# A change to a kernel

A Trainium2 kernel in raw Bass. Each change is traced through the code before it is run; then its result is given, and at the end why.

## The inputs

From the reference program:

~~~python
kernel_name = 'mk_flamingo_gated_d1_seqx_r4_3ad7b4'
~~~

The reference program's inputs, by name, type and shape:

~~~text
x: float32 [32, 100, 256]
ctx_1024: float32 [32, 361, 256]
mask_BxSxS2_bf1: bool [32, 100, 361]
g_xattn: float32 [1]
g_ffn: float32 [1]
L0_xattn_Wq: float32 [256, 256]
L0_xattn_bq: float32 [256]
L0_xattn_Wk: float32 [256, 256]
L0_xattn_bk: float32 [256]
L0_xattn_Wv: float32 [256, 256]
L0_xattn_bv: float32 [256]
L0_xattn_Wo: float32 [256, 256]
L0_xattn_bo: float32 [256]
L0_ffn_q_w: float32 [1024, 256]
L0_ffn_k_w: float32 [1024, 256]
L0_ffn_v_w: float32 [64, 256, 128]
L0_ffn_o_w: float32 [64, 128, 256]
L0_ffn_sel_v_w: float32 [64, 256]
L0_ffn_sel_o_w: float32 [64, 256]
L0_ffn_route_scale: float32 [1]
~~~

## The kernel

This version passes the check below. Parts that the changes do not touch are left out, as marked.

~~~python
from contextlib import ExitStack
import concourse.bass as bass
from concourse import mybir
F32 = mybir.dt.float32
F16 = mybir.dt.float16
U8 = mybir.dt.uint8
ALU = mybir.AluOpType
ACT = mybir.ActivationFunctionType
AX = mybir.AxisListType.X
NB, SQ, SK, D = 32, 100, 361, 256
T = NB * SQ
P = 128
NT = T // P
DC = D // P
XH, XD = 16, 16
XG = P // XD
KC = 3
CLOSE = 4
HEAD = (0, 2, 4, 6, 1, 3, 5, 7, 8, 10, 12, 14, 9, 11, 13, 15)
KW = -(-SK // KC)
SKP = KC * KW
KL = SK - (KC - 1) * KW
H, E, PD = 8, 8, 128
HE = H * E
WS = 64.0
EPS = 1e-5
BIG = 3.4028234663852886e38
NW = 400
NC = T // NW
def at_least(eng, sem, value):
    if not isinstance(value, int) or value > 0:
        eng.wait_ge(sem, value)
def pass_wait(eng, passed):
    eng.sem_inc(passed, 1)
class Batch:
    def __init__(self, n, par, half):
        self.n, self.par, self.half = n, par, half
    def next(self):
        return Batch(self.n + 1, 1 - self.par, self.half + self.par)
    def before(self):
        return Batch(self.n - 1, 1 - self.par, self.half - (1 - self.par))
def fixed(n):
    return Batch(n, n % 2, n // 2)
# ... lines 44 to 58 stand in the diff
    def sbuf(self, name, shape, dt=F32):
        return self.ctx.enter_context(self.nc.sbuf_tensor(name, shape, dt))
    def psum(self, name, shape):
        return self.ctx.enter_context(self.nc.psum_tensor(name, shape, F32))
    def sem(self, name):
        return self.ctx.enter_context(self.nc.semaphore(name))
    def sems(self, name, n):
        return [self.sem(f"{name}_{i}") for i in range(n)]
def rstd_steps(dve, mv, std, rstd, half, s_step, s_std, base):
    var = mv[:, :, 1]
    dve.tensor_scalar(var, var, EPS, None, ALU.add).then_inc(s_step, 1)
    dve.wait_ge(s_std, 1)
    dve.reciprocal(rstd[:, :], std[:, :]).then_inc(s_step, 1)
    dve.wait_ge(s_step, base + 2)
    dve.tensor_tensor(half[:, :], rstd[:, :], rstd[:, :], ALU.mult).then_inc(s_step, 1)
    dve.wait_ge(s_step, base + 3)
    dve.tensor_tensor(half[:, :], half[:, :], var, ALU.mult).then_inc(s_step, 1)
    dve.wait_ge(s_step, base + 4)
    dve.tensor_scalar(half[:, :], half[:, :], -0.5, 1.5, ALU.mult, ALU.add).then_inc(s_step, 1)
    dve.wait_ge(s_step, base + 5)
    dve.tensor_tensor(rstd[:, :], rstd[:, :], half[:, :], ALU.mult).then_inc(s_step, 1)
    dve.wait_ge(s_step, base + 6)
def stage_queries(nc, k, cross, x, g_xattn, g_ffn, wq_t, bq, ctx_t, weights, biases, q_parts):
    with ExitStack() as ctx:
        m = Store(nc, ctx)
        xt = m.sbuf("q_x", [P, NT, D])
        xn = m.sbuf("q_xn", [P, 2, D])
        xnt = m.sbuf("q_xnt", [P, DC, T])
        wq = m.sbuf("q_wq", [P, DC, D])
        bqc = m.sbuf("q_bq", [P, DC])
        st = m.sbuf("q_st", [P, NT, 6])
        mv = m.sbuf("q_mv", [P, NT, 2])
        std, rstd, half = (m.sbuf(n, [P, NT]) for n in ("q_std", "q_rstd", "q_half"))
# ... lines 92 to 104 left out
        with nc.Block() as block:
            @block.sync
            def _(sp):
# ... lines 108 to 134 left out
            def _(pool):
# ... lines 136 to 161 left out
            def _(dve):
# ... lines 163 to 186 left out
            def _(act):
                act.wait_ge(s_g, 32)
                act.activation(k.tanh_g[:, :], k.tanh_g[:, :], ACT.Tanh).then_inc(s_tanh, 1)
                act.wait_ge(s_step, 1)
                act.activation(std[:, :], mv[:, :, 1], ACT.Sqrt).then_inc(s_std, 1)
                for t in range(NT):
                    act.wait_ge(s_t, t + 1)
                    act.activation(xnt[:, :, t * P:(t + 1) * P],
                                   pt[:, t % 2, 0:DC * P].rearrange("p (c n) -> p c n", c=DC),
                                   ACT.Copy).then_inc(s_xnt, 1)
                act.wait_ge(s_w, 32)
                for n in range(DC * NC):
                    c, w = n % DC, n // DC
                    act.wait_ge(s_q, n + 1)
                    act.activation(qhi[:, c, w * NW:(w + 1) * NW], pq[:, n % 4, 0:NW],
                                   ACT.Identity, bias=bqc[:, c:c + 1]).then_inc(s_hi, 1)
            @block.tensor
            def _(pe):
                pe.wait_ge(s_id, 2)
                for t in range(NT):
                    pe.wait_ge(s_xn, t + 1)
                    at_least(pe, s_xnt, t - 1)
                    for c in range(DC):
                        last = pe.transpose(pt[:, t % 2, c * P:(c + 1) * P],
                                            xn[:, t % 2, c * P:(c + 1) * P], k.ident[:, :])
                    last.then_inc(s_t, 1)
                pe.wait_ge(s_w, 32)
                pe.wait_ge(s_xnt, NT)
                for n in range(DC * NC):
                    c, w = n % DC, n // DC
                    at_least(pe, s_lo, n - 3)
                    for kc in range(DC):
                        last = pe.matmul(pq[:, n % 4, 0:NW], wq[:, kc, c * P:(c + 1) * P],
                                         xnt[:, kc, w * NW:(w + 1) * NW],
# ... lines 221 to 227 stand in the diff
    def lagging(b, i, lag, work):
        if lag <= i < XH + lag:
# ... lines 230 to 235 stand in the diff
        whi, wlo, ctxb, ctxh, ctxl = cross.whi, cross.wlo, cross.ctxb, cross.ctxh, cross.ctxl
        qst, vz, ex = cross.qst, cross.vz, cross.ex
        ones = m.sbuf("c_ones", [P, P])
        bvb = m.sbuf("c_bvb", [P, DC, P])
        tgbo = m.sbuf("c_tgbo", [P, D])
        khi, klo = (m.sbuf(f"c_k{n}", [P, 2, DC, SK], F16) for n in ("hi", "lo"))
        kst = m.sbuf("c_kst", [P, 2, XH // 2, SK], F16)
        mraw = m.sbuf("c_mraw", [SQ, 2, SK], U8)
        mbias = m.sbuf("c_mbias", [SQ, 2, SK])
        xb = m.sbuf("c_xb", [SQ, 2, D])
        xbias = m.sbuf("c_xbias", [SQ, 2, D])
        x1b = big[0:SQ, :].rearrange("p (b d) -> p b d", d=D)
        st, smv = m.sbuf("c_st", [SQ, 6]), m.sbuf("c_smv", [SQ, 2])
        sm = m.sbuf("c_sm", [SQ, 4, SK])
        nmax = m.sbuf("c_nmax", [SQ, 4])
        ext = m.sbuf("c_ext", [KW, RING, KC * SQ])
        den = m.sbuf("c_den", [SQ, 2, XH])
        rden = m.sbuf("c_rden", [SQ, XH])
        rdx = m.sbuf("c_rdx", [SQ, XH, XD])
        rt = m.sbuf("c_rt", [P, DC * SQ])
        an = m.sbuf("c_an", [P, DC * SQ])
        p_s = m.psum("c_ps", [P, 2, 512])
        p_t = m.psum("c_pt", [P, 2, 512])
        p_a = m.psum("c_pa", [P, 2, 512])
        p_p = m.psum("c_pp", [P, 2, 512])
        s_one, s_bvb, s_bo, s_tg = (m.sem(f"c_s_{n}") for n in ("one", "bvb", "bo", "tg"))
        s_ctx, s_kwh, s_kwl, s_kst, s_qst, s_mask, s_x, s_st = (
            m.sems(f"c_s_{n}", 2) for n in ("ctx", "kwh", "kwl", "kst", "qst", "mask", "x", "st"))
        s_k, s_khi, s_klo, s_v, s_vz, s_mb, s_xb = (
            m.sem(f"c_s_{n}") for n in ("k", "khi", "klo", "v", "vz", "mb", "xb"))
        s_s, s_sm, s_ex, s_t, s_extd, s_exta, s_pv = (
            m.sem(f"c_s_{n}") for n in ("s", "sm", "ex", "tr", "extd", "exta", "pv"))
# ... lines 268 to 272 left out
        def wait_copy(eng, b, h):
            if h < 0:
                if is_first(b):
                    return
                b, h = b.before(), h + XH
            by_act = sum(j in ACT_COPIES for j in range(h + 1))
            if h in ACT_COPIES:
                eng.wait_ge(s_exta, len(ACT_COPIES) * b.n + by_act)
            else:
                eng.wait_ge(s_extd, (XH - len(ACT_COPIES)) * b.n + h + 1 - by_act)
        with nc.Block() as block:
            @block.sync
            def _(sp):
                def load_ctx(b):
                    at_least(sp, s_cl, b.n - 1)
                    sp.dma_start(ctxb[:, b.par, :, :],
                                 ctx_t[b.n, :, :].rearrange("(c p) s -> p c s", p=P)
                                 ).then_inc(s_ctx[b.par], 16)
                def load_queries(b):
                    at_least(sp, s_s, XH * (b.n - 1))
                    for ab in range(2):
                        for r in range(4):
                            row = 64 * ab + XD * r
                            src = q_parts[r // 2, :, bass.ds(b.n * SQ, SQ)].rearrange(
                                "(j a d) q -> a d j q", a=2, d=XD)
                            sp.dma_start(qst[row:row + XD, b.par, ab::2, :], src[ab]).then_inc(s_qst[b.par], 16)
                def load_rest(b):
                    at_least(sp, s_mb, b.n - 1)
                    pass_wait(sp, s_pass_sp)
                    sp.dma_start(mraw[:, b.par, :], mask[b.n, :, :]).then_inc(s_mask[b.par], 16)
                    at_least(sp, s_xb, b.n - 1)
                    sp.dma_start(xb[:, b.par, :], x[bass.ds(b.n * SQ, SQ), :]).then_inc(s_x[b.par], 16)
                def stack_keys(b):
                    for part, done, src, landed in ((0, s_khi, khi, s_kwh), (1, s_klo, klo, s_kwl)):
                        sp.wait_ge(done, DC * (b.n + 1))
                        sp.dma_start(k_parts[b.par, part, :, :].rearrange("(c p) s -> p c s", p=P),
                                     src[:, b.par, :, :]).then_inc(landed[b.par], 16)
                    at_least(sp, s_s, XH * (b.n - 1))
                    for part, landed in enumerate((s_kwh, s_kwl)):
                        sp.wait_ge(landed[b.par], 16 * (b.half + 1))
                        src = k_parts[b.par, part, :, :].rearrange("(j a d) s -> a d j s", a=2, d=XD)
                        for ab in range(2):
                            for r in (part, part + 2):
                                row = 64 * ab + XD * r
                                sp.dma_start(kst[row:row + XD, b.par, :, :], src[ab]
                                             ).then_inc(s_kst[b.par], 16)
                def store(b):
                    sp.wait_ge(s_x1, b.n + 1)
                    sp.dma_start(x1[bass.ds(b.n * SQ, SQ), :], x1b[:, b.n, :]).then_inc(s_st[b.par], 16)
                for par in range(2):
# ... lines 323 to 337 stand in the diff
                store(fixed(NB - 1))
                for par in range(2):
                    sp.wait_ge(s_st[par], 16 * NB // 2)
            @block.gpsimd
            def _(pool):
                def split(b):
                    pool.wait_ge(s_ctx[b.par], 16 * (b.half + 1))
                    at_least(pool, s_v, KC * (b.n - 1))
                    pass_wait(pool, s_pass_pool)
                    pool.tensor_copy(ctxh[:, b.par, :, :], ctxb[:, b.par, :, :]).then_inc(s_ch, 1)
                    pool.wait_ge(s_ch, b.n + 1)
                    pool.tensor_tensor(ctxl[:, b.par, :, :], ctxb[:, b.par, :, :], ctxh[:, b.par, :, :],
                                       ALU.subtract).then_inc(s_cl, 1)
                pool.sem_inc(s_ch, 2)
                pool.sem_inc(s_cl, 2)
                pool.wait_ge(s_tg, 1)
                def body(b):
                    pool.wait_ge(s_mask[b.par], 16 * (b.half + 1))
                    at_least(pool, s_sm, XH * (b.n - 1))
                    pass_wait(pool, s_pass_pool)
                    pool.tensor_scalar(mbias[:, b.par, :], mraw[:, b.par, :], BIG, -BIG,
                                       ALU.mult, ALU.add).then_inc(s_mb, 1)
                    pool.wait_ge(s_x[b.par], 16 * (b.half + 1))
# ... lines 361 to 368 stand in the diff
                dve.memset(ones[:, :], 1.0).then_inc(s_one, 1)
                dve.wait_ge(s_one, 1)
                for c in range(DC):
                    dve.tensor_scalar(bvb[:, c, :], ones[:, :], bvc[:, c:c + 1], None,
                                      ALU.mult).then_inc(s_bvb, 1)
                def key_lo(b, c):
                    dve.wait_ge(s_khi, DC * b.n + c + 1)
                    at_least(dve, s_kwl[b.par], 16 * b.half)
                    dve.scalar_tensor_tensor(out=klo[:, b.par, c, :], in0=p_p[:, c, 0:SK],
                                             scalar=bkc[:, c:c + 1], in1=khi[:, b.par, c, :],
                                             op0=ALU.add, op1=ALU.subtract).then_inc(s_klo, 1)
                def masked(b, h):
                    if h == 0:
                        dve.wait_ge(s_mb, b.n + 1)
                    dve.wait_ge(s_s, XH * b.n + h + 1)
                    at_least(dve, s_ex, XH * b.n + h - 3)
                    pass_wait(dve, s_pass_dve)
                    dve.tensor_tensor_reduce(
                        out=sm[:, h % 4, :], in0=p_s[0:SQ, h % 2, 0:SK], in1=mbias[:, b.par, :],
                        scale=-0.25 / WS, scalar=BIG, op0=ALU.add, op1=ALU.min,
                        accum_out=nmax[:, h % 4:h % 4 + 1]).then_inc(s_sm, 1)
                def copy_ext(b, h):
                    if h in ACT_COPIES:
                        return
                    dve.wait_ge(s_t, XH * b.n + h + 1)
                    at_least(dve, s_pv, XH * b.n + h + 1 - RING)
                    dve.tensor_copy(ext[:, h % RING, :], p_t[0:KW, h % 2, 0:KC * SQ]).then_inc(s_extd, 1)
                def rden_spread(b):
                    dve.wait_ge(s_ex, XH * (b.n + 1))
                    dve.reciprocal(rden[:, :], den[:, b.par, :]).then_inc(s_rd, 1)
                    dve.wait_ge(s_rd, b.n + 1)
                    at_least(dve, s_r, b.n)
                    dve.tensor_copy(rdx[:, :, :], rden[:, :].unsqueeze(2).broadcast_to([SQ, XH, XD])
                                    ).then_inc(s_rdx, 1)
                def normalize(b):
                    dve.wait_ge(s_pv, XH * (b.n + 1))
                    dve.wait_ge(s_rt, b.n + 1)
                    at_least(dve, s_o, b.n)
                    dve.tensor_tensor(an[:, :], p_a[:, b.par, 0:DC * SQ], rt[:, :], ALU.mult).then_inc(s_an, 1)
                def residual(b):
                    dve.wait_ge(s_o, b.n + 1)
                    dve.wait_ge(s_xb, b.n + 1)
                    dve.scalar_tensor_tensor(out=x1b[:, b.n, :], in0=p_a[0:SQ, b.par, 0:D],
                                             scalar=k.tanh_g[0:SQ, 0:1], in1=xbias[:, b.par, :],
                                             op0=ALU.mult, op1=ALU.add).then_inc(s_x1, 1)
                def moments(b):
                    dve.wait_ge(s_x1, b.n + 1)
                    at_least(dve, s_mv, b.n)
                    pass_wait(dve, s_pass_dve)
                    dve.bn_stats(st[:, :], x1b[:, b.n, :]).then_inc(s_bn, 1)
                def mean_var(b):
                    dve.wait_ge(s_bn, b.n + 1)
                    at_least(dve, s_kept, b.n)
                    pass_wait(dve, s_pass_dve)
                    dve.bn_aggr(smv[:, :], st[:, :]).then_inc(s_mv, 1)
# ... lines 424 to 431 stand in the diff
                def body(b):
# ... lines 433 to 456 stand in the diff
                moments(last)
                mean_var(last)
                keep(last)
            @block.scalar
            def _(act):
                def key_hi(b, c):
                    act.wait_ge(s_k, DC * b.n + c + 1)
                    at_least(act, s_kwh[b.par], 16 * b.half)
                    act.activation(khi[:, b.par, c, :], p_p[:, c, 0:SK], ACT.Identity,
                                   bias=bkc[:, c:c + 1]).then_inc(s_khi, 1)
                def values(b, c):
                    if c == 0:
                        at_least(act, s_pv, XH * (b.n - 1))
                    act.wait_ge(s_v, KC * b.n + c + 1)
                    rows = KW if c < KC - 1 else KL
                    act.activation(vz[0:rows, b.par, c, :, 0:3:2, :],
                                   p_p[0:rows, c % 2, 0:D].rearrange("p (j a d) -> p j a d", a=2, d=XD),
                                   ACT.Copy, scale=1.0 / WS).then_inc(s_vz, 1)
                def exp(b, h):
                    if h == 0:
                        at_least(act, s_rd, b.n - 1)
                    act.wait_ge(s_sm, XH * b.n + h + 1)
                    at_least(act, s_t, XH * b.n + h - 3)
                    act.activation(ex[:, h % 4, 0:SK], sm[:, h % 4, :], ACT.Exp, scale=-1.0,
                                   bias=nmax[:, h % 4:h % 4 + 1],
                                   accum_out=den[:, b.par, HEAD[h]:HEAD[h] + 1]).then_inc(s_ex, 1)
                def copy_rt(b):
                    act.wait_ge(s_r, b.n + 1)
                    at_least(act, s_an, b.n)
                    act.activation(rt[:, :], p_a[:, b.par, RT:RT + DC * SQ], ACT.Copy).then_inc(s_rt, 1)
                key_hi(fixed(0), 0)
# ... lines 488 to 493 stand in the diff
                    act.wait_ge(s_t, XH * b.n + h + 1)
                    at_least(act, s_pv, XH * b.n + h + 1 - RING)
                    act.activation(ext[:, h % RING, :], p_t[0:KW, h % 2, 0:KC * SQ], ACT.Copy
# ... lines 497 to 514 stand in the diff
                def keys(b, c, kc):
                    if kc == 0:
                        if c == 0:
                            pe.wait_ge(s_cl, b.n + 1)
                        at_least(pe, s_vz, KC * b.n - c)
                    for i, (w, x) in enumerate(((whi, ctxh), (whi, ctxl), (wlo, ctxh))):
                        last = pe.matmul(p_p[:, c, 0:SK], w[:, 0, kc, c * P:(c + 1) * P],
                                         x[:, b.par, kc, :], start=kc == 0 and i == 0,
                                         stop=kc == DC - 1 and i == 2)
                    if kc == DC - 1:
                        last.then_inc(s_k, 1)
                def values(b, c, kc):
                    if kc == 0:
                        if c == KC - 1:
                            pe.wait_ge(s_vz, KC * b.n + 1)
                        else:
                            pe.wait_ge(s_klo, DC * b.n + c + 1)
                    rows = KW if c < KC - 1 else KL
                    for i, (x, w) in enumerate(((ctxh, whi), (ctxh, wlo), (ctxl, whi))):
                        last = pe.matmul(p_p[0:rows, c % 2, 0:D], x[:, b.par, kc, c * KW:c * KW + rows],
                                         w[:, 1, kc, :], start=kc == 0 and i == 0,
                                         stop=kc == DC - 1 and i == 2)
                    if kc == DC - 1:
                        last.then_inc(s_v, 1)
                def scores(b, h):
                    if h == 0:
                        pe.wait_ge(s_kst[b.par], 128 * (b.half + 1))
                        pe.wait_ge(s_qst[b.par], 128 * (b.half + 1))
                    at_least(pe, s_sm, XH * b.n + h - 1)
                    pe.matmul(p_s[0:SQ, h % 2, 0:SK], qst[:, b.par, HEAD[h], :], kst[:, b.par, HEAD[h] // 2, :],
                              start=True, stop=True).then_inc(s_s, 1)
                def turn(b, h):
                    pe.wait_ge(s_ex, XH * b.n + h + 1)
# ... lines 548 to 553 left out
                    if h % CLOSE != CLOSE - 1:
                        return
                    first = h - CLOSE + 1
                    if first == 0:
                        pe.wait_ge(s_vz, KC * (b.n + 1))
                        at_least(pe, s_x1, b.n - 1)
                    mine = range(first, h + 1)
                    for by_act in (False, True):
                        copied = [n for n in mine if (n in ACT_COPIES) == by_act]
                        if copied:
                            wait_copy(pe, b, copied[-1])
                    for c in range(KC):
                        for n in range(first, h + 1):
                            head = HEAD[n]
                            row, col, odd = 32 * (head % XG // 2), SQ * (head // XG), head % 2
                            v = vz[:, b.par, c, head // 2, :, :].rearrange("p a d -> p (a d)")
                            last = pe.matmul(p_a[row:row + 32, b.par, col:col + SQ],
                                             v[:, XD * odd:XD * odd + 32],
                                             ext[:, n % RING, c * SQ:(c + 1) * SQ],
                                             start=odd == 0 and c == 0, stop=odd == 1 and c == KC - 1)
                            if c == KC - 1:
                                last.then_inc(s_pv, 1)
                def turn_rden(b):
                    pe.wait_ge(s_rdx, b.n + 1)
                    for c in range(DC):
                        src = rdx[:, c * XG:(c + 1) * XG, :].rearrange("p h d -> p (h d)")
                        last = pe.transpose(p_a[:, b.par, RT + c * SQ:RT + (c + 1) * SQ], src,
                                            k.ident[0:SQ, 0:SQ])
                    last.then_inc(s_r, 1)
                def project(b, c):
                    if c == 0:
                        pe.wait_ge(s_an, b.n + 1)
                    last = pe.matmul(p_a[0:SQ, b.par, 0:D], an[:, c * SQ:(c + 1) * SQ], wo[:, c, :],
# ... lines 587 to 612 stand in the diff
                        lagging(b, i, LAG_T, turn)
                        lagging(b, i, LAG_A, attend)
                batches(pe, body)
                last = fixed(NB - 1)
                for i in range(XH, XH + LAG_A):
                    lagging(last, i, LAG_T, turn)
                    lagging(last, i, LAG_A, attend)
                turn_rden(last)
                for c in range(DC):
                    project(last, c)
def stage_experts_in(nc, k, big, mv, sel_t, q_t, k_t, v_t, rs, qk_out, v_out):
    with ExitStack() as ctx:
        m = Store(nc, ctx)
        x1t = big[0:SQ, :].rearrange("p (b d) -> p b d", d=D)
        prob = big[:, 0:T].rearrange("p (g e) -> p g e", e=E)
        pick2 = big[:, T:2 * T].rearrange("p (g e) -> p g e", e=E)
        pick1 = k.gates[:, :].rearrange("p (g e) -> p g e", e=E)
        xhi, xlo = (m.sbuf(f"e_x{n}", [P, DC, T], F16) for n in ("hi", "lo"))
        std, rstd, half = (m.sbuf(n, [SQ, NB]) for n in ("e_std", "e_rstd", "e_half"))
        wst = m.sbuf("e_wst", [P, 2, DC, H * PD])
        sst = m.sbuf("e_sst", [P, DC, P])
        shi, slo = (m.sbuf(f"e_s{n}", [P, DC, P], F16) for n in ("hi", "lo"))
        qkhi, qklo = (m.sbuf(f"e_qk{n}", [P, DC, 2 * H * PD], F16) for n in ("hi", "lo"))
        vhi, vlo = (m.sbuf(f"e_v{n}", [P, DC, HE * PD], F16) for n in ("hi", "lo"))
        out = m.sbuf("e_out", [P, 2 * T])
        qko = out[:, :].rearrange("p (u t) -> p u t", u=2)
        vout = out[:, :].rearrange("p (t a d) -> p t a d", a=2, d=PD)
        xn = out[0:SQ, 0:4 * D].rearrange("p (b d) -> p b d", d=D)
        order = m.sbuf("e_order", [P, E])
        rsb = m.sbuf("e_rs", [P, 1])
        m1, m2, top, tot = (m.sbuf(f"e_{n}", [P, NT * 2 * H]) for n in ("m1", "m2", "top", "tot"))
        acc = m.sbuf("e_acc", [P, 2, 2, PD])
# ... lines 645 to 661 left out
        def normalize(eng, b):
            return eng.tensor_scalar(xn[:, b % 4, :], x1t[:, b, :], mv[0:SQ, b, 0:1], rstd[:, b:b + 1],
                                     ALU.subtract, ALU.mult)
        def logit_tiles(t, lag=0):
            old = lambda t: (t - 1) * SQ // P if 1 <= t < NB else NT if t >= NB else 0
# ... lines 667 to 672 left out
        PARTS = NB // 8
        with nc.Block() as block:
            @block.sync
            def _(sp):
# ... lines 677 to 682 left out
                with sp.Fori(0, H) as i:
# ... lines 684 to 686 left out
                with sp.Fori(0, H // 2) as i:
# ... lines 688 to 699 left out
            def _(pool):
# ... lines 701 to 705 left out
                for b in range(3, NB, 4):
# ... lines 707 to 733 left out
                with pool.Fori(0, H // 2) as i:
                    for g in range(5):
                        pool.wait_ge(s_vst[g], 16 * i + 16)
                        pass_wait(pool, s_pass)
                        with pool.Fori(5 * g, 5 * g + 5) as t:
# ... lines 739 to 741 left out
            def _(dve):
# ... lines 743 to 748 left out
                for t in range(NB):
# ... lines 750 to 759 left out
                x_lo(NB - 2)
                x_lo(NB - 1)
# ... lines 762 to 831 left out
                with dve.Fori(0, H // 2) as i:
                    with dve.Fori(0, NT) as t:
# ... lines 834 to 836 left out
            def _(act):
# ... lines 838 to 845 left out
                for t in range(NB):
# ... lines 847 to 851 left out
                    if t >= NB // 2 and t % 2 == 0:
                        w, part = divmod((t - NB // 2) // 2, PARTS)
# ... lines 854 to 859 left out
                for n in (*logit_tiles(NB - 1), *logit_tiles(NB)):
                    probabilities(n)
                act.sem_inc(s_qe, QF)
                with act.Fori(0, H) as i:
# ... lines 864 to 878 left out
                with act.Fori(0, H // 2) as i:
                    with act.Fori(0, NT) as t:
# ... lines 881 to 883 left out
            def _(pe):
# ... lines 885 to 895 left out
                for t in range(NB):
# ... lines 897 to 907 left out
                for n in logit_tiles(NB):
                    logits(n)
                pe.wait_ge(s_p, NT)
                for part in range(2):
                    pe.wait_ge(s_wlo, 2 + part)
                    with pe.Fori(part * H, (part + 1) * H) as u:
# ... lines 914 to 936 left out
                with pe.Fori(0, H // 2) as i:
                    with pe.Fori(0, NT) as t:
                        unit(i, t, 0)
                        unit(i, t, 1)
def stage_attention_out(nc, k, x1, qk, v, o_w, y):
# ... lines 942 to 944 left out
    NGR = NB // GB
    TT = 3
    ACT_PAIRS = ((2,), (0, 3), (2,))
# ... lines 948 to 954 left out
        def __init__(self, h, j, place, last=False):
# ... lines 956 to 963 left out
    def attention_alone(eng, group, piece=lambda h, buf, jj: None):
        for jj in range(2):
            group(fixed(jj), ())
            piece(0, 0, 2 * jj)
            piece(0, 0, 2 * jj + 1)
        with eng.Fori(1, NGR // 2) as jj:
            group(Batch(2 * jj, 0, jj), ())
            group(Batch(2 * jj + 1, 1, jj), ())
    def heads(eng, group, tile, piece, rest, end=lambda x: None):
        def turns(h, buf, more, jj):
            for u in range(2):
# ... lines 975 to 980 left out
                else:
                    for p, x in enumerate(tiles):
                        tile(h, buf, x)
                        if not (isinstance(jj, int) and u == 0):
                            end(Tile(h, 2 * jj + u - 1, p))
        def head(h, buf, more):
# ... lines 987 to 989 left out
            with eng.Fori(0 if more else 1, NGR // 2) as jj:
# ... lines 991 to 996 left out
        with eng.Fori(0, H // 2 - 1) as i:
# ... lines 998 to 1001 left out
    with ExitStack() as ctx:
# ... lines 1003 to 1026 left out
        with nc.Block() as block:
            @block.sync
            def _(sp):
# ... lines 1030 to 1048 left out
                def groups(h, jj, last=False):
                    for u in range(2):
                        b = Batch(NGR * h + 2 * jj + u, u, NGR // 2 * h + jj)
                        if not (last and u == 1):
                            load_qk(b.next())
# ... lines 1054 to 1058 left out
                load_qk(fixed(0))
                load_qk(fixed(1))
                load_v(fixed(0))
                for jj in range(PIECES):
                    load_piece(0, jj)
                load_qk(fixed(2))
                load_v(fixed(1))
                load_x1(0)
                load_x1(1)
                with sp.Fori(1, NGR // 2) as jj:
                    groups(0, jj)
                    load_x1(jj + 1)
                with sp.Fori(1, H - 1) as h:
                    with sp.Fori(0, NGR // 2) as jj:
                        groups(h, jj)
                        weights(h, jj)
                with sp.Fori(0, NGR // 2 - 1) as jj:
# ... lines 1076 to 1086 left out
            def _(pool):
# ... lines 1088 to 1113 left out
            def _(dve):
# ... lines 1115 to 1128 left out
                def copy_ext(b):
# ... lines 1130 to 1136 left out
                def tile(h, buf, x):
                    dve.wait_ge(s_pool, 2 * (x.act + len(ACT_PAIRS[x.place])))
                    for r, q in enumerate(DVE_PAIRS[x.place]):
                        n = x.dve + r
                        dve.wait_ge(s_p, 4 * NT * h + 4 * x.t + q + 1)
                        for j, (into, chain, ahead) in enumerate(((main, s_main, 0),
                                                                  (side, s_side, DVE_AHEAD))):
                            if r > 0:
                                dve.wait_ge(chain, ahead + n)
# ... lines 1146 to 1149 left out
                def group(b, tiles):
                    maxima(b)
                    if not is_first(b):
                        copy_ext(b.before())
# ... lines 1154 to 1156 left out
                    if not is_first(b):
                        low(b.before(), place(b.before()))
# ... lines 1159 to 1168 left out
                def rest():
                    b = fixed(NB * H // GB - 1)
                    copy_ext(b)
# ... lines 1172 to 1179 left out
            def _(act):
# ... lines 1181 to 1194 left out
                def tile(h, buf, x):
                    for r, q in enumerate(ACT_PAIRS[x.place]):
                        act.wait_ge(s_p, 4 * NT * h + 4 * x.t + q + 1)
                        if r == 0:
                            before = len(ACT_PAIRS[-1 if x.last else (x.place - 1) % TT])
                            act.wait_ge(s_pool, POOL_AHEAD + 2 * (x.act - before))
# ... lines 1201 to 1204 left out
                def group(b, tiles):
# ... lines 1206 to 1208 left out
                    if not is_first(b):
                        high(b.before(), place(b.before()))
                    for one in tiles[1:]:
                        one()
                def piece(h, buf, jj):
                    act.wait_ge(s_w, 16 * (PIECES if isinstance(h, int) and h == 0 else PIECES * h + jj + 1))
# ... lines 1215 to 1218 left out
                def rest():
                    b = fixed(NB * H // GB - 1)
# ... lines 1221 to 1223 left out
            def _(pe):
# ... lines 1225 to 1248 left out
                def tile(h, buf, x):
# ... lines 1250 to 1254 left out
                    before = TT - 1 if x.place == 0 or x.last else x.place - 1
                    for q in range(4):
                        if q in ACT_PAIRS[before]:
                            left = len(ACT_PAIRS[before]) - 1 - ACT_PAIRS[before].index(q)
                            pe.wait_ge(s_av, 2 * (ACT_AHEAD + x.act - left))
                        else:
                            left = len(DVE_PAIRS[before]) - 1 - DVE_PAIRS[before].index(q)
# ... lines 1262 to 1268 left out
                def group(b, tiles):
                    scores(b)
                    if not is_first(b):
                        turn(b.before())
                    if tiles:
                        tiles[0]()
                    if not is_first(b):
                        attend(b.before())
                    for one in tiles[1:]:
                        one()
                def rest():
                    b = fixed(NB * H // GB - 1)
# ... lines 1281 to 1293 left out
def cross_inputs(nc, ctx):
# ... lines 1295 to 1302 left out
    c.qst = m.sbuf("c_qst", [P, 2, XH, SQ], F16)
    c.vz = m.sbuf("c_v", [KW, 2, KC, XH // 2, 3, XD])
    c.ex = m.sbuf("c_ex", [SQ, 4, SKP])
    return c
def flamingo(nc, x, ctx_t, mask, g_xattn, g_ffn, wq, bq, wk, bk, wv, bv, wo, bo, sel, qw, kw, vw, ow, rs, y):
    def scratch(name, shape, dt=F32):
        return nc.dram_tensor(name, shape, dt, kind="Internal").ap()
# ... lines 1310 to 1314 left out
    with ExitStack() as ctx:
        k = constants(nc, ctx)
        with ExitStack() as inner:
            m = Store(nc, inner)
            big = m.sbuf("big", [P, NB * D])
            mv = m.sbuf("x1_mv", [P, NB, 2])
# ... lines 1321 to 1326 left out
def kernel(**inputs):
# ... lines 1328 to 1356 left out
    args = [nc.dram_tensor(n, a.shape, mybir.dt.from_np(a.dtype), kind="ExternalInput").ap()
            for n, a in ins.items()]
    y = nc.dram_tensor("y", (T, D), F32, kind="ExternalOutput").ap()
    flamingo(nc, *args, y)
    r = run_bass_kernel_spmd(nc, [ins], core_ids=[0])
    return r.results[0]["y"].reshape(NB, SQ, D)
~~~

## The check

Each version is built for the chip and then run in the instruction-level simulator with its race detector on. The run must end, and the outputs must be finite and agree with the reference within bounds. A version can fail by a data race, a semaphore race, a deadlock, NaN or inf, wrong values, a read of memory that it has not written, or a refusal by the build. The simulator fills memory that was never written with NaN and refuses most reads of bytes that still belong to an earlier tile. The race detector takes semaphore waits and drains, with what follows from them, as order. Queue order serves between TensorE's matmuls and transposes, except in the row-tile case below; on another engine it does not order a compute instruction's write after an earlier compute instruction's read, whatever the distance. It also counts as data races, when nothing orders them, two engines on one PSUM bank and 32-partition quadrant, reads included; two matmuls from different row tiles of one tiling mode into one bank and quadrant; and two Pool instructions in which different Q7 cores both read or both write the same 16 partitions, the cores being counted from each operand's start partition. A wait on an engine's compute instruction covers its earlier compute instructions. Most reads of SBUF or PSUM bytes last written under another tensor's name are refused, padding included.

## Change 1, to the kernel above

~~~diff
--- before.py
+++ after.py
@@ -44,15 +44,21 @@
 def batches(eng, body):
     body(fixed(0))
     body(fixed(1))
-    with eng.Fori(1, NB // 2 - 1) as i:
+    with eng.Fori(1, NB // 2 - 2) as i:
         body(Batch(2 * i, 0, i))
         body(Batch(2 * i + 1, 1, i))
-    body(fixed(NB - 2))
-    body(fixed(NB - 1))
+    for n in range(NB - 4, NB):
+        body(fixed(n))
 def is_first(b):
     return isinstance(b.n, int) and b.n == 0
 def is_last(b):
     return isinstance(b.n, int) and b.n == NB - 1
+def later(b, n):
+    if isinstance(b.n, int) and b.n + n >= NB:
+        return None
+    for _ in range(n):
+        b = b.next()
+    return b
 class Store:
     def __init__(self, nc, ctx):
         self.nc, self.ctx = nc, ctx
@@ -221,7 +227,7 @@
                                          start=kc == 0, stop=kc == DC - 1)
                     last.then_inc(s_q, 1)
 def stage_cross(nc, k, cross, x, ctx_t, mask, q_parts, k_parts, big, mv, x1):
-    LAG_T, LAG_C, LAG_A = 3, 4, 5
+    LAG_T, LAG_C, LAG_E, LAG_A = 3, 4, 3, 5
     RING = 2 * CLOSE
     RT = 256
     ACT_COPIES = (1, 4, 7, 10, 13, 15)
@@ -230,6 +236,9 @@
             work(b, i - lag)
         elif i < lag and not is_first(b):
             work(b.before(), i - lag + XH)
+    def two_back(b, work):
+        if not is_first(b) and not is_first(b.before()):
+            work(b.before().before())
     with ExitStack() as ctx:
         m = Store(nc, ctx)
         wo, bkc, bvc, bor = cross.w[:, 2, :, :], cross.bkc, cross.bvc, cross.bor
@@ -323,15 +332,18 @@
                     sp.sem_inc(s_ctx[par], 16)
                 load_rest(fixed(0))
                 load_queries(fixed(0))
+                load_ctx(fixed(2))
                 stack_keys(fixed(0))
+                stack_keys(fixed(1))
                 def body(b):
                     if not is_last(b):
                         n = b.next()
                         load_queries(n)
                         load_rest(n)
-                        if not is_last(n):
-                            load_ctx(n.next())
-                        stack_keys(n)
+                    if later(b, 3):
+                        load_ctx(later(b, 3))
+                    if later(b, 2):
+                        stack_keys(later(b, 2))
                     if not is_first(b):
                         store(b.before())
                 batches(sp, body)
@@ -361,8 +373,9 @@
                     at_least(pool, s_x1, b.n - 1)
                     pool.tensor_tensor(xbias[:, b.par, :], xb[:, b.par, :], tgbo[0:SQ, :],
                                        ALU.add).then_inc(s_xb, 1)
-                    if not is_last(b) and not is_last(b.next()):
-                        split(b.next().next())
+                    if later(b, 3):
+                        split(later(b, 3))
+                split(fixed(2))
                 batches(pool, body)
             @block.vector
             def _(dve):
@@ -424,8 +437,9 @@
                 def keep(b):
                     dve.wait_ge(s_mv, b.n + 1)
                     dve.tensor_copy(mv[0:SQ, b.n, :], smv[:, :]).then_inc(s_kept, 1)
-                key_lo(fixed(0), 0)
-                key_lo(fixed(0), 1)
+                for n in range(2):
+                    for c in range(DC):
+                        key_lo(fixed(n), c)
                 dve.wait_ge(s_bo, 1)
                 dve.tensor_scalar(tgbo[:, :], p_a[:, 0, 0:D], k.tanh_g[:, 0:1], None,
                                   ALU.mult).then_inc(s_tg, 1)
@@ -433,24 +447,28 @@
                     for i in range(XH):
                         lagging(b, i, LAG_C, copy_ext)
                         masked(b, i)
-                        if i in (3, 5) and not is_last(b):
-                            key_lo(b.next(), i // 2 - 1)
+                        if i in (13, 15) and later(b, 2):
+                            key_lo(later(b, 2), (13, 15).index(i))
                         if i == 2 and not is_first(b):
                             rden_spread(b.before())
-                        if i == 7 and not is_first(b):
+                        if i == 9 and not is_first(b):
                             normalize(b.before())
-                        if i == 12 and not is_first(b):
-                            residual(b.before())
-                        if i == 13 and not is_first(b):
-                            moments(b.before())
-                        if i == 14 and not is_first(b):
-                            mean_var(b.before())
-                        if i == 15 and not is_first(b):
-                            keep(b.before())
+                        if i == 0:
+                            two_back(b, residual)
+                        if i == 1:
+                            two_back(b, moments)
+                        if i == 2:
+                            two_back(b, mean_var)
+                        if i == 3:
+                            two_back(b, keep)
                 batches(dve, body)
                 last = fixed(NB - 1)
+                residual(last.before())
+                moments(last.before())
                 for i in range(XH, XH + LAG_C):
                     lagging(last, i, LAG_C, copy_ext)
+                mean_var(last.before())
+                keep(last.before())
                 rden_spread(last)
                 normalize(last)
                 residual(last)
@@ -488,6 +506,8 @@
                 key_hi(fixed(0), 1)
                 for c in range(KC):
                     values(fixed(0), c)
+                key_hi(fixed(1), 0)
+                key_hi(fixed(1), 1)
                 def copy_ext(b, h):
                     if h not in ACT_COPIES:
                         return
@@ -497,18 +517,20 @@
                                    ).then_inc(s_exta, 1)
                 def body(b):
                     for i in range(XH):
-                        lagging(b, i, LAG_C, copy_ext)
-                        if i in (2, 4) and not is_last(b):
-                            key_hi(b.next(), i // 2 - 1)
-                        if i == 6 and not is_first(b):
+                        lagging(b, i, LAG_E, copy_ext)
+                        if i in (13, 15) and later(b, 2):
+                            key_hi(later(b, 2), (13, 15).index(i))
+                        if i == 8 and not is_first(b):
                             copy_rt(b.before())
+                        if i == 4 and not is_last(b):
+                            values(b.next(), 0)
                         exp(b, i)
-                        if i in (8, 10, 14) and not is_last(b):
-                            values(b.next(), (8, 10, 14).index(i))
+                        if i in (6, 10) and not is_last(b):
+                            values(b.next(), (4, 6, 10).index(i))
                 batches(act, body)
                 last = fixed(NB - 1)
-                for i in range(XH, XH + LAG_C):
-                    lagging(last, i, LAG_C, copy_ext)
+                for i in range(XH, XH + LAG_E):
+                    lagging(last, i, LAG_E, copy_ext)
                 copy_rt(last)
             @block.tensor
             def _(pe):
@@ -587,26 +609,31 @@
                                      start=c == 0, stop=c == DC - 1)
                     if c == DC - 1:
                         last.then_inc(s_o, 1)
+                def project_all(b):
+                    for c in range(DC):
+                        project(b, c)
                 for n in range(DC * DC):
                     keys(fixed(0), n // DC, n % DC)
                 for n in range(KC * DC):
                     values(fixed(0), n // DC, n % DC)
+                for n in range(DC * DC):
+                    keys(fixed(1), n // DC, n % DC)
                 pe.wait_ge(s_bvb, DC)
                 for c in range(DC):
                     pe.matmul(p_a[:, 0, 0:D], bvb[:, c, :], wo[:, c, :], start=c == 0, stop=False)
                 pe.matmul(p_a[:, 0, 0:D], ones[0:1, :], bor[:, :], start=False,
                           stop=True).then_inc(s_bo, 1)
                 pe.wait_ge(s_tg, 1)
-                ahead = {0: (keys, 0, 0), 1: (keys, 0, 1), 2: (keys, 1, 0), 3: (keys, 1, 1),
-                         6: (values, 0, 0), 7: (values, 0, 1), 8: (values, 1, 0), 9: (values, 1, 1),
-                         12: (values, 2, 0), 13: (values, 2, 1)}
-                behind = {5: (turn_rden,), 10: (project, 0), 11: (project, 1)}
+                ahead = {1: (1, values, 0, 0), 2: (1, values, 0, 1), 3: (1, values, 1, 0), 5: (1, values, 1, 1),
+                         7: (1, values, 2, 0), 9: (1, values, 2, 1),
+                         10: (2, keys, 0, 0), 11: (2, keys, 0, 1), 13: (2, keys, 1, 0), 14: (2, keys, 1, 1)}
+                behind = {6: (turn_rden,), 15: (project_all,)}
                 def body(b):
                     for i in range(XH):
                         scores(b, i)
-                        if i in ahead and not is_last(b):
-                            work, *args = ahead[i]
-                            work(b.next(), *args)
+                        if i in ahead and later(b, ahead[i][0]):
+                            n, work, *args = ahead[i]
+                            work(later(b, n), *args)
                         if i in behind and not is_first(b):
                             work, *args = behind[i]
                             work(b.before(), *args)
~~~

### Trace

1. The hunks, in order.
- `batches`: Fori covers i = 1..13 (batches 2..27), with 28..31 unrolled. `later(b, n)` is new.
- Constants: `LAG_E = 3` is new, for the ScalarE copies into `ext`; `two_back` is new.
- sync: `load_ctx` runs three batches ahead and `stack_keys` two; load_ctx(2) and stack_keys(1) enter the prologue. Touches ctxb, k_parts, kst, s_ctx, s_kwh, s_kwl, s_kst.
- gpsimd: `split` three ahead, with split(2) in the prologue (ctxh, ctxl, s_ch, s_cl).
- vector: key_lo(1) in the prologue, then key_lo(b+2) at 13 and 15; normalize at 9; residual, moments, mean_var, keep two back at 0..3; tail extended.
- scalar: key_hi(1) in the prologue, key_hi(b+2) at 13 and 15, copy_rt at 8, values(b+1) at 4 (before exp), 6 and 10, copies at lag 3.
- tensor: keys(1) in the prologue; `ahead` and `behind` retimed; projection in one piece at 15. Touches p_p, p_a, s_k, s_v, s_vz, s_o.

2. Batches. Do the counts stay whole? Bodies are 0, 1, then 2i and 2i+1 for i = 1..13, then 28..31: 32 in all. In the loop the largest n is 27, so `later(b, 3)` reaches 30, and fixed(28) reaches 31; fixed(29) gives None. `two_back` on fixed(1) sees `is_first(b.before())` and skips; batch 2 handles 0, batch 31 handles 29, and the tail handles 30 and 31. Every batch is served once.

3. sync and gpsimd prologue. load_ctx(2) waits s_cl >= 1, met by `pool.sem_inc(s_cl, 2)`. split(2) waits s_ctx[0] >= 32 (the 16 added by sp plus the DMA's 16) and s_v >= 3, which is values(0) on TensorE. It rewrites ctxh[0] only after the values(0) matmuls, the last readers. For split(b+3) the wait is s_v >= 3(b+2), which covers values(b+1), the last reader of that parity. stack_keys(1) waits s_khi >= 4 and s_klo >= 4, now supplied by the prologue. Closed.

4. p_p banks in the TensorE prologue. values(0,0) waits s_klo >= 1, values(0,1) waits s_klo >= 2, values(0,2) waits s_vz >= 1. keys(1,0) waits s_vz >= 3 and keys(1,1) s_vz >= 2. ScalarE issues values(0,0..2) before key_hi(1,0), so all three arrive. key_lo(1,c) waits s_khi >= 3 + c, so VectorE and ScalarE do not read one bank together. s_bo and s_tg follow. The prologue ends with s_vz = 3.

5. VectorE two-back work. residual(b-2) at i = 0 waits s_o >= b-1, from `project_all` in TensorE body(b-1) at i = 15. That waits s_an >= b-1, from normalize in body(b-1) at i = 9. attend(b) starts a p_a bank only after `at_least(pe, s_x1, b.n - 1)`, which is residual(b-2). On gpsimd, mbias(b) precedes the s_x1 wait, so masked(b,0) is not held up by it. No cycle here.

6. ScalarE values(b+1,0) at i = 4 waits s_pv >= 16b, the attend of (b-1,15). TensorE runs that at i = 4 of body b, after scores(b,4) and turn(b,1). Its ScalarE copies are 13 and 15; copy 15 is at ScalarE i = 2, fed by turn(b-1,15) at TensorE i = 2. scores(b,4) needs s_sm >= 16b+3, turn(b,1) needs exp(b,1); both precede ScalarE i = 4. Closed; in batch 0 the value is 0 and no wait is emitted.

7. TensorE i = 7, batch 0: values(1,2,0) waits s_vz >= 4. ScalarE supplies it at i = 4, after copy_ext(0,1) (s_t >= 2, turn(0,1), TensorE i = 4). The wait is met. values(1,1) reaches s_v at TensorE i = 5 and s_vz = 5 at ScalarE i = 6. values(1,2) finishes at TensorE i = 9, so s_v = 6.

8. TensorE i = 10, batch 0. The body order is `scores(b, i)`, then `ahead`, then `behind`, then `lagging(b, i, LAG_T, turn)`. `ahead[10]` is `(2, keys, 0, 0)`, so keys(2,0,0) executes `at_least(pe, s_vz, KC * b.n - c)` = s_vz >= 6. Seven turns have been issued so far, turn(0,0) to turn(0,6). Does ScalarE supply the sixth s_vz without needing TensorE to go past this point? The sixth is values(1,2), issued at ScalarE i = 10 after exp(0,10). The first thing in that same trip is `lagging(b, i, LAG_E, copy_ext)`: 10 - 3 = 7, and 7 is in `ACT_COPIES = (1, 4, 7, 10, 13, 15)`. So copy_ext(0,7) executes `act.wait_ge(s_t, XH * b.n + h + 1)` = s_t >= 8.

9. Who raises s_t to 8? The incrementing lines of `turn` are left out, but exp's wait of s_t >= 16b+h-3 for reuse of four ex slots, and copy_ext's h + 1, fix one increment per turn. The eighth is turn(0,7), which TensorE reaches at i = 10 through LAG_T = 3, after `ahead`. TensorE therefore holds at s_vz = 5 waiting for 6, with turn(0,7) behind that wait. ScalarE holds at s_t = 7 waiting for 8, with values(1,2) behind it. TensorE's reordering only pulls weight loads ahead and the Trainium skill has matmuls start in program order; ScalarE is strict FIFO. Neither wait can be passed.

10. Can the other engines break it? s_vz is incremented only in ScalarE's `values`, and s_t only by TensorE. VectorE can reach masked(0,10) (scores(0,10) is issued before the wait), but it feeds neither semaphore. With the old lag of 4, trip 10 would have handled copy 6, a VectorE copy, so the shift to `LAG_E` together with keys at 10 closes the cycle.

11. Remaining places, briefly. TensorE i = 11 to 14 carry the rest of keys(b+2), whose waits come after the blocked point. keys(b+2,1) would wait s_vz >= 3(b+2)-1, less strict. khi reuse by key_hi(b+2) waits s_kwh[par] >= 16·half, covering the previous store of that parity. The normalize chain at 6, 8, 9 (turn_rden, copy_rt, normalize) runs forward only. No unordered pair turned up before trip 10 of batch 0.

12. Weighing. The mutual wait of steps 8 and 9 holds on every schedule and comes in the first batch body, before any result of this stage is complete. It depends on program order and counts alone, not on timing. The forecast is a hang: TensorE on s_vz >= 6 and ScalarE on s_t >= 8.

Verdict before the run: it deadlocks (chance of passing: 3 in 100).

### Result

The version deadlocked.

~~~text
DeadlockException: Deadlock detected!
simulate(): machine quiescent with 12 timeline(s) still parked — deadlock:
  Core 0: PE waits for ACT, ACT waits for PE.
  The program has branches, so an instruction said to be still to come may never run.
  Core 0: PE is stuck at I-3100 (Matmult, kernel.py:543): c_s_vz (Sem150) is 5 and must be >= 6. ACT I-2214 (Activation, kernel.py:490) would add 1, but comes 3 instructions after I-2209, where ACT is stuck; 18 more instructions would add to it.
  Core 0: ACT is stuck at I-2209 (Activation, kernel.py:516): c_s_tr (Sem156) is 7 and must be >= 8. PE I-3107 (Matmult, kernel.py:572) would add 1, but comes 6 instructions after I-3100, where PE is stuck; 120 more instructions would add to it.
  Core 0: DVE is stuck at I-1089 (EventSemaphore, just before kernel.py:399): c_s_s (Sem153) is 11 and must be >= 12. PE I-3109 (Matmult, kernel.py:566) would add 1, but comes 7 instructions after I-3100, where PE is stuck; 116 more instructions would add to it.
  Core 0: SP is stuck at I-580 (DMACopy, kernel.py:317): c_s_khi (Sem147) is 4 and must be >= 6. ACT I-2226 (Activation, kernel.py:483) would add 1, but comes 11 instructions after I-2209, where ACT is stuck; 11 more 
~~~

## Trying a fix

Steps 8 and 9 found this. PE I-3100 is keys(2,0,0), with c_s_vz 5 of 6; ACT I-2209 is copy_ext(0,7), with c_s_tr 7 of 8. The repair must issue turn(0,7) first: keys starts at trip 11, and LAG_E stays 3.

~~~diff
--- before.py
+++ after.py
@@ -627,5 +627,5 @@
                 ahead = {1: (1, values, 0, 0), 2: (1, values, 0, 1), 3: (1, values, 1, 0), 5: (1, values, 1, 1),
                          7: (1, values, 2, 0), 9: (1, values, 2, 1),
-                         10: (2, keys, 0, 0), 11: (2, keys, 0, 1), 13: (2, keys, 1, 0), 14: (2, keys, 1, 1)}
+                         11: (2, keys, 0, 0), 12: (2, keys, 0, 1), 13: (2, keys, 1, 0), 14: (2, keys, 1, 1)}
                 behind = {6: (turn_rden,), 15: (project_all,)}
                 def body(b):
~~~

turn(b,7) now precedes the s_vz wait, so ScalarE can finish trip 10 and reach 3(b+2). keys(b+2,0) ends at trip 12, still before key_hi at 13; keys(b+2,1) keeps its places. The four pieces keep their order, so no count or PSUM bank order changes. The remaining risk is a second fault in the later batches or the tail that the early hang hid, such as an unordered reuse; the printed waits show none. Chance of passing: 86 in 100.

The patched version passed the check.

The pass confirms that the first keys matmul after turn(b,7) ends the mutual wait and that all 32 batches and the tail hold in the simulator; the patched version was not run on a chip. The patch cures the fault: no wait is removed or added. It gives up one trip of lead for keys(b+2,0). The try's sentence that the repair must issue turn(0,7) first is too strict: issuing values(b+1,2) ahead of `copy_ext` in ScalarE trip 10 would also do by the counts (not run).

## Why change 1 failed

The deciding rule is the code's: each of the two waits stood, in its engine's program order, ahead of the increment that the other needed. The first kernel was protected because it asked for keys(b+2) only at i = 0 of body b+1, after turn(b,7) and the other turns that the values copies depend on. The Trainium skill has ScalarE strict FIFO and matmuls in program order, so a chip would hang as well.

The trace in hindsight. The forecast of a hang was right, and steps 8 and 9 decided it. Step 9 rested on left-out lines of `turn` for one s_t increment per head; the message supports that count and names the TensorE instruction that would add the next one. Step 10 is borne out: VectorE passed masked(0,10) and stands at s_s 11, needing 12. SP at s_khi 4, needing 6, fits stack_keys(2) and shows that stack_keys(1) got its 4, as step 3 said. The first run stopped in batch 0 and could not test what steps 5 and 11 closed about later batches; the patched version ran through them and passed.

To carry over. When work is moved between trips of two engines that pace each other by semaphores, list in program order, over the trips that the move touches, every wait ahead of each increment on both engines, including the conditional copies that a changed lag brings into a trip. A wait and its supplier placed at the same trip number need this most.
